# A change to a kernel

A Trainium2 kernel in Tile for eight cores. Each change is traced through the code before it is run; then its result is given, and at the end why.

## The inputs

From the reference program:

~~~python
kernel_name = 'mk_seq_preln_d1_jaxref_r8_cb554c'
~~~

The reference program's inputs, by name, type and shape, before any split over the cores:

~~~text
L0_attn_x: bfloat16 [4, 1024, 256]
L0_attn_W_attn: bfloat16 [256, 576]
L0_attn_W_out: bfloat16 [1024, 256]
L0_attn_b_out: bfloat16 [256]
L0_ffn_W_base: bfloat16 [256, 256]
L0_ffn_b_base: bfloat16 [256]
L0_ffn_A_s: bfloat16 [256, 16]
L0_ffn_B_s: bfloat16 [16, 256]
L0_ffn_A_r: bfloat16 [6, 256, 16]
L0_ffn_B_r: bfloat16 [6, 16, 256]
L0_ffn_W_router: bfloat16 [256, 6]
L0_ffn_b_router: bfloat16 [6]
~~~

## The kernel

This version passes the check below.

~~~python
from contextlib import ExitStack
import numpy as np
import ml_dtypes
import concourse.bass as bass
import concourse.tile as tile
from concourse import mybir
BF = mybir.dt.bfloat16
FH = mybir.dt.float16
F32 = mybir.dt.float32
U32 = mybir.dt.uint32
AF = mybir.ActivationFunctionType
OP = mybir.AluOpType
ET = mybir.EngineType
GROUPS = [list(range(8))]
LO, HI = 1e-28, 1e28
EPS = 1e-5
def input_shard_spec():
    return {"L0_attn_x": (("core_a", "core_b"), None, None)}
def _tables():
    pos = np.arange(1024, dtype=np.float64)
    inv = 1.0 / 10000.0 ** (np.arange(0, 16, 2, dtype=np.float64) / 16)
    ang = np.concatenate([pos[:, None] * inv, pos[:, None] * inv], axis=1).T
    sgn = np.where(np.arange(16) < 8, -1.0, 1.0)[:, None]
    c, s = np.cos(ang), np.sin(ang) * sgn
    tk = np.tile(np.concatenate([c, s, c, s], axis=0), (2, 1))
    tq = 0.25 * np.tile(np.concatenate([c, c, s, s], axis=0), (2, 1))
    tk = tk.reshape(128, 2, 512).transpose(1, 0, 2)
    tq = tq.reshape(128, 2, 512).transpose(1, 0, 2)
    return tk.astype(np.float16), tq.astype(np.float16)
def kernel(tc: tile.TileContext, ins: dict, outs: list) -> None:
    nc = tc.nc
    out = outs[0]
    x = ins["L0_attn_x"]
    tk_np, tq_np = _tables()
    tk_d = nc.inline_tensor(np.ascontiguousarray(tk_np), name="tk_tab")
    tq_d = nc.inline_tensor(np.ascontiguousarray(tq_np), name="tq_tab")
    idh_d = nc.inline_tensor(np.eye(128, dtype=np.float16), name="idh_tab")
    idb_d = nc.inline_tensor(np.eye(128, dtype=ml_dtypes.bfloat16), name="idb_tab")
    pid = nc.sync.partition_id()
    half = nc.sync.snap(pid % 2)
    other = nc.sync.snap(1 - half)
    with ExitStack() as es:
        cpool = es.enter_context(tc.sbuf_pool(name="const", bufs=1))
        wk = es.enter_context(tc.sbuf_pool(name="work", bufs=2))
        ppool = es.enter_context(tc.sbuf_pool(name="pp", bufs=14))
        ps_s = es.enter_context(tc.psum_pool(name="ps_s", bufs=2))
        ps_a = es.enter_context(tc.psum_pool(name="ps_a", bufs=1))
        ps_m = es.enter_context(tc.psum_pool(name="ps_m", bufs=2))
        nc.scalar.preload_act_table_set("natural_log_exp_and_others")
        x_sb = cpool.tile([128, 8, 256], BF, name="x_sb")
        tk = cpool.tile([128, 2, 512], FH, name="tk")
        tq = cpool.tile([128, 512], FH, name="tq")
        def load_x(a, b, h_, off):
            nc.sync.dma_start(out=x_sb[:, a:b, :], in_=x[0, bass.ds(h_ * 512 + off * 128, (b - a) * 128), :].rearrange("(t p) d -> p t d", p=128))
        wat = cpool.tile([128, 2, 576], BF, name="wat")
        wat_src = ins["L0_attn_W_attn"].rearrange("(c p) n -> p c n", p=128)
        nc.scalar.dma_start(out=wat[:, :, 0:320], in_=wat_src[:, :, 0:320])
        identh = cpool.tile([128, 128], FH, name="identh")
        nc.scalar.dma_start(out=identh[:], in_=idh_d[:, :])
        load_x(0, 2, half, 0)
        load_x(2, 4, half, 2)
        nc.sync.dma_start(out=tk[:, 0:1, :], in_=tk_d[bass.ds(half, 1), :, :].rearrange("o p n -> p o n"))
        nc.sync.dma_start(out=tq[:].unsqueeze(1), in_=tq_d[bass.ds(half, 1), :, :].rearrange("o p n -> p o n"))
        load_x(4, 8, other, 0)
        nc.sync.dma_start(out=tk[:, 1:2, :], in_=tk_d[bass.ds(other, 1), :, :].rearrange("o p n -> p o n"))
        nc.sync.dma_start(out=wat[:, :, 320:576], in_=wat_src[:, :, 320:576])
        ident = cpool.tile([128, 128], BF, name="ident")
        nc.sync.dma_start(out=ident[:], in_=idb_d[:, :])
        wout = cpool.tile([128, 2, 4, 256], BF, name="wout")
        wo_src = ins["L0_attn_W_out"].rearrange("(a j i e) n -> a j e i n", a=2, j=2, i=4)
        for gp in range(2):
            for j in range(2):
                nc.sync.dma_start(out=wout[64 * j:64 * j + 64, gp, :, :], in_=wo_src[gp, j])
        bo_bc = cpool.tile([128, 256], BF, name="bo_bc")
        nc.sync.dma_start(out=bo_bc[:], in_=ins["L0_attn_b_out"][:].unsqueeze(0).to_broadcast([128, 256]))
        bb_bc = cpool.tile([128, 256], BF, name="bb_bc")
        nc.sync.dma_start(out=bb_bc[:], in_=ins["L0_ffn_b_base"][:].unsqueeze(0).to_broadcast([128, 256]))
        br_bc = cpool.tile([128, 6], BF, name="br_bc")
        nc.sync.dma_start(out=br_bc[:], in_=ins["L0_ffn_b_router"][:].unsqueeze(0).to_broadcast([128, 6]))
        wbase = cpool.tile([128, 2, 256], BF, name="wbase")
        nc.sync.dma_start(out=wbase[:], in_=ins["L0_ffn_W_base"].rearrange("(c p) n -> p c n", p=128))
        acat = cpool.tile([128, 2, 120], BF, name="acat")
        bcat = cpool.tile([112, 256], BF, name="bcat")
        for c in range(2):
            nc.sync.dma_start(out=acat[:, c, 0:16], in_=ins["L0_ffn_A_s"][c * 128:(c + 1) * 128, :])
            nc.sync.dma_start(
                out=acat[:, c, 16:112].rearrange("p (e r) -> p e r", e=6),
                in_=ins["L0_ffn_A_r"][:, c * 128:(c + 1) * 128, :].rearrange("e p r -> p e r"))
            nc.sync.dma_start(out=acat[:, c, 112:118], in_=ins["L0_ffn_W_router"][c * 128:(c + 1) * 128, :])
        nc.sync.dma_start(out=bcat[0:16, :], in_=ins["L0_ffn_B_s"][:, :])
        nc.sync.dma_start(out=bcat[16:112, :], in_=ins["L0_ffn_B_r"].rearrange("e r d -> (e r) d"))
        zw = cpool.tile([128, 512], BF, name="zw")
        epst = cpool.tile([128, 2], F32, name="epst")
        negh = cpool.tile([128, 1], F32, name="negh")
        iota6 = cpool.tile([128, 6], F32, name="iota6")
        ones32 = cpool.tile([128, 128], F32, name="ones32")
        V_sb = cpool.tile([128, 8, 4, 65], BF, name="V_sb")
        lgs = [cpool.tile([128, 8], F32, name=f"lg{i}") for i in range(2)]
        w7s = [cpool.tile([128, 7], F32, name=f"w7{i}") for i in range(2)]
        wq = cpool.tile([128, 2, 4, 4, 2, 16], BF, name="wq")
        wkk = cpool.tile([128, 2, 4, 2, 16], BF, name="wkk")
        wqx = cpool.tile([128, 2, 4, 4, 4, 16], BF, name="wqx")
        wkx = cpool.tile([128, 2, 4, 4, 16], BF, name="wkx")
        KT = [cpool.tile([128, 1024], FH, name=f"KT{g}") for g in range(2)]
        QT = [cpool.tile([128, 4, 512], FH, name=f"QT{g}") for g in range(2)]
        xT = cpool.tile([128, 2, 1024], FH, name="xT")
        xn = cpool.tile([128, 8, 256], FH, name="xn")
        st = cpool.tile([128, 8, 6], F32, name="st")
        mv = cpool.tile([128, 8, 2], F32, name="mv")
        rstd = cpool.tile([128, 8], F32, name="rstd")
        nb = cpool.tile([128, 8], F32, name="nb")
        xb = cpool.tile([128, 4, 256], F32, name="xb")
        rall = cpool.tile([128, 4, 2, 2, 4], F32, name="rall")
        every = cpool.tile([128, 4, 8, 256], BF, name="every")
        ov = out.rearrange("b (h q p) d -> q p (b h) d", h=2, q=4)
        tkf = tk[:].rearrange("p a b -> p (a b)")
        def w_q(gp, c, i):
            return wqx[:, c, i, 2 * gp:2 * gp + 2, :, :].rearrange("p g b d -> p (g b d)")
        def w_k(gp, c):
            return wkx[:, c, 2 * gp:2 * gp + 2, :, :].rearrange("p g b d -> p (g b d)")
        def prep_k(c):
            ks = wat[:, c, 256:320].rearrange("p (g d) -> p g d", g=4)
            for b in range(2):
                nc.vector.tensor_copy(wkx[:, c, :, 2 * b, :], ks)
                nc.vector.tensor_copy(wkx[:, c, :, 2 * b + 1, 0:8], ks[:, :, 8:16])
                nc.vector.tensor_copy(wkx[:, c, :, 2 * b + 1, 8:16], ks[:, :, 0:8])
        def prep_q(eng, gp, c):
            qs = wat[:, c, 0:256].rearrange("p (g i d) -> p i g d", g=4, i=4)[:, :, 2 * gp:2 * gp + 2, :]
            gs = slice(2 * gp, 2 * gp + 2)
            for b in range(2):
                eng(wqx[:, c, :, gs, b, :], qs)
                eng(wqx[:, c, :, gs, 2 + b, 0:8], qs[:, :, :, 8:16])
                eng(wqx[:, c, :, gs, 2 + b, 8:16], qs[:, :, :, 0:8])
        def q_mm(gp, qc, pool, tag):
            pq = pool.tile([128, 4, 128], F32, name="pq", tag=tag)
            for i in range(4):
                for c in range(2):
                    nc.tensor.matmul(pq[:, i, :], lhsT=w_q(gp, c, i), rhs=xT[:, c, qc * 128:(qc + 1) * 128], start=(c == 0), stop=(c == 1))
            return pq
        def q_mul(pq, dst, qc):
            nc.vector.tensor_tensor(out=dst[:, :, qc * 128:(qc + 1) * 128], in0=pq[:],
                                    in1=tq[:, qc * 128:(qc + 1) * 128].unsqueeze(1).to_broadcast([128, 4, 128]), op=OP.mult)
        def q_chunk(gp, qc, dst=None):
            q_mul(q_mm(gp, qc, ps_m, "m"), dst or QT[gp], qc)
        def k_mm(gp, t0, n):
            w = n * 128
            pk = ps_m.tile([128, 512], F32, name="pk", tag="m")
            for c in range(2):
                nc.tensor.matmul(pk[:, 0:w], lhsT=w_k(gp, c), rhs=xT[:, c, t0 * 128:t0 * 128 + w], start=(c == 0), stop=(c == 1))
            return pk
        def k_mul(pk, dst, t0, n):
            w = n * 128
            nc.vector.tensor_tensor(out=dst[:, t0 * 128:t0 * 128 + w], in0=pk[:, 0:w], in1=tkf[:, t0 * 128:t0 * 128 + w], op=OP.mult)
        def k_chunk(gp, t0, n, dst=None):
            k_mul(k_mm(gp, t0, n), dst or KT[gp], t0, n)
        def v_chunk(t):
            pv = ps_m.tile([128, 2, 256], F32, name="pv", tag="m")
            for j in range(2):
                for c in range(2):
                    nc.tensor.matmul(pv[:, j, :], lhsT=xT[:, c, (t + j) * 128:(t + j + 1) * 128], rhs=wat[:, c, 320:576],
                                     start=(c == 0), stop=(c == 1))
            nc.vector.tensor_copy(V_sb[:, t:t + 2, :, 0:64], pv[:].rearrange("p j (g e) -> p j g e", g=4))
        def bn(t):
            nc.vector.bn_stats(st[:, t, :], x_sb[:, t, :])
            nc.vector.bn_aggr(mv[:, t, :], st[:, t, :])
        def rst(a, b):
            nc.scalar.activation(rstd[:, a:b], mv[:, a:b, 1], AF.Ln, bias=epst[:, 0:1])
            nc.scalar.activation(rstd[:, a:b], rstd[:, a:b], AF.Exp, scale=-0.5)
        def xn_dve(t):
            nc.vector.tensor_scalar(out=xn[:, t, :], in0=x_sb[:, t, :], scalar1=mv[:, t, 0:1], scalar2=rstd[:, t:t + 1],
                                    op0=OP.subtract, op1=OP.mult)
        def xn_pool(a, b):
            for t in range(a, b):
                nc.gpsimd.tensor_scalar(out=nb[:, t:t + 1], in0=mv[:, t, 0:1], scalar1=rstd[:, t:t + 1], scalar2=-1.0,
                                        op0=OP.mult, op1=OP.mult)
                nc.gpsimd.tensor_scalar(out=xn[:, t, :], in0=x_sb[:, t, :], scalar1=rstd[:, t:t + 1], scalar2=nb[:, t:t + 1],
                                        op0=OP.mult, op1=OP.add)
        def tr_x(t, n):
            pt = ps_m.tile([128, 2, 2, 128], FH, name="pt", tag="m")
            for k in range(n):
                for c in range(2):
                    nc.tensor.transpose(pt[:, c, k, :], xn[:, t + k, c * 128:(c + 1) * 128], identh[:])
            return pt
        def cp_x(eng, pt, t, n):
            eng(xT[:, :, t * 128:(t + n) * 128], pt[:, :, 0:n, :].rearrange("p c k q -> p c k q"))
        def scores(u):
            qc, gp, kt = u
            s = ps_s.tile([128, 2, 512], F32, name="s", tag="s")
            for j in range(2):
                nc.tensor.matmul(s[:, j, :], lhsT=KT[gp][64 * j:64 * j + 64, kt * 128:(kt + 1) * 128],
                                 rhs=QT[gp][64 * j:64 * j + 64, :, qc * 128:(qc + 1) * 128], start=True, stop=True)
            return s
        def expo(s):
            p = ppool.tile([128, 2, 4, 128], BF, name="p")
            nc.scalar.activation(p[:].rearrange("p j i q -> p j (i q)"), s[:], AF.Exp)
            return p
        def pv_mm(acc, p, u):
            qc, gp, kt = u
            for j in range(2):
                for i in range(4):
                    nc.tensor.matmul(acc[:, j, i * 65:(i + 1) * 65], lhsT=p[:, j, i, :], rhs=V_sb[:, kt, 2 * gp + j, :],
                                     start=(kt == 0 and i == 0), stop=(kt == 7 and i == 3), skip_group_check=True)
        def evac(acc, qc, gp):
            av = acc[:, :, 0:260].rearrange("p j (i e) -> p j i e", i=4)
            r = rall[:, qc, gp, :, :]
            nc.vector.reciprocal(r, av[:, :, :, 64])
            ctx = wk.tile([128, 4, 2, 64], BF, name="ctx", tag="ctx")
            nc.vector.tensor_tensor(out=ctx[:].rearrange("p i j e -> p j i e"), in0=av[:, :, :, 0:64],
                                    in1=r.unsqueeze(3).to_broadcast([128, 2, 4, 64]), op=OP.mult)
            return ctx
        def ctx_t(ctx):
            pc = ps_m.tile([128, 4, 128], BF, name="pc", tag="m")
            for i in range(4):
                nc.tensor.transpose(pc[:, i, :], ctx[:, i, :, :].rearrange("p j e -> p (j e)"), ident[:])
            ctxT = wk.tile([128, 4, 128], BF, name="ctxT", tag="ctxT", bufs=4)
            nc.vector.tensor_copy(ctxT[:], pc[:])
            return ctxT
        def tail(qc, cts, last, post):
            po = ps_m.tile([128, 256], F32, name="po", tag="m")
            for b in range(8):
                nc.tensor.matmul(po[:], lhsT=cts[b // 4][:, b % 4, :], rhs=wout[:, b // 4, b % 4, :], start=(b == 0), stop=(b == 7))
            h = wk.tile([128, 256], F32, name="h")
            hc = wk.tile([128, 256], BF, name="hc")
            rs = wk.tile([128, 1], F32, name="rs")
            s2 = wk.tile([128, 6], F32, name="s2")
            m2 = wk.tile([128, 2], F32, name="m2")
            nc.vector.tensor_tensor(out=h[:], in0=po[:], in1=xb[:, qc, :], op=OP.add)
            nc.vector.bn_stats(s2[:], h[:])
            nc.vector.bn_aggr(m2[:], s2[:])
            yield
            nc.vector.tensor_scalar(out=hc[:], in0=h[:], scalar1=m2[:, 0:1], scalar2=None, op0=OP.subtract)
            if last:
                nc.scalar.activation(rs[:], m2[:, 1:2], AF.Ln, bias=epst[:, 0:1])
                nc.scalar.activation(rs[:], rs[:], AF.Exp, scale=-0.5)
            else:
                ve = wk.tile([128, 1], F32, name="ve")
                nc.gpsimd.tensor_scalar(out=ve[:], in0=m2[:, 1:2], scalar1=1.0, scalar2=EPS, op0=OP.mult, op1=OP.add)
                nc.gpsimd.tensor_tensor(out=rs[:], in0=ve[:], in1=negh[:], op=OP.pow)
            h2 = wk.tile([128, 256], F32, name="h2")
            nc.gpsimd.tensor_tensor(out=h2[:], in0=h[:], in1=bb_bc[:], op=OP.add)
            yield
            px = ps_m.tile([128, 2, 128], BF, name="px", tag="m")
            for c in range(2):
                nc.tensor.transpose(px[:, c, :], hc[:, c * 128:(c + 1) * 128], ident[:])
            xt2 = wk.tile([128, 2, 128], BF, name="xt2")
            nc.vector.tensor_copy(xt2[:], px[:])
            yield
            ph = ps_m.tile([128, 120], F32, name="ph", tag="m")
            for c in range(2):
                nc.tensor.matmul(ph[:, 0:118], lhsT=xt2[:, c, :], rhs=acat[:, c, 0:118], start=(c == 0), stop=(c == 1))
            pf = ps_m.tile([128, 256], F32, name="pf", tag="m")
            for c in range(2):
                nc.tensor.matmul(pf[:], lhsT=xt2[:, c, :], rhs=wbase[:, c, :], start=(c == 0), stop=False)
            lg, w7 = lgs[qc % 2], w7s[qc % 2]
            nc.vector.scalar_tensor_tensor(out=lg[:, 0:6], in0=ph[:, 112:118], scalar=rs[:], in1=br_bc[:], op0=OP.mult, op1=OP.add)
            m8 = wk.tile([128, 8], F32, name="m8")
            nc.vector.max(m8[:], lg[:])
            d6 = wk.tile([128, 6], F32, name="d6")
            nc.vector.tensor_scalar(out=d6[:], in0=lg[:, 0:6], scalar1=m8[:, 0:1], scalar2=None, op0=OP.subtract)
            i8 = wk.tile([128, 8], U32, name="i8")
            nc.vector.max_index(i8[:], m8[:], lg[:])
            f2 = wk.tile([128, 2], F32, name="f2")
            nc.vector.tensor_copy(f2[:], i8[:, 0:2])
            oh = wk.tile([128, 6], F32, name="oh")
            nc.vector.tensor_scalar(out=oh[:], in0=iota6[:], scalar1=f2[:, 0:1], scalar2=None, op0=OP.is_equal)
            oh2 = wk.tile([128, 6], F32, name="oh2")
            nc.vector.scalar_tensor_tensor(out=oh2[:], in0=iota6[:], scalar=f2[:, 1:2], in1=oh[:], op0=OP.is_equal, op1=OP.add)
            yield
            e6 = wk.tile([128, 6], F32, name="e6")
            se = wk.tile([128, 1], F32, name="se")
            nc.scalar.activation(e6[:], d6[:], AF.Exp, accum_out=se[:])
            yield
            rse = wk.tile([128, 1], F32, name="rse")
            nc.vector.reciprocal(rse[:], se[:])
            nc.vector.scalar_tensor_tensor(out=w7[:, 1:7], in0=e6[:], scalar=rse[:], in1=oh2[:], op0=OP.mult, op1=OP.mult)
            hw = wk.tile([128, 112], BF, name="hw")
            nc.vector.tensor_tensor(out=hw[:].rearrange("p (e r) -> p e r", e=7), in0=ph[:, 0:112].rearrange("p (e r) -> p e r", e=7),
                                    in1=w7[:].unsqueeze(2).to_broadcast([128, 7, 16]), op=OP.mult)
            yield
            pw = ps_m.tile([128, 128], BF, name="pw", tag="m")
            nc.tensor.transpose(pw[0:112, :], hw[:], ident[:])
            hwT = wk.tile([112, 128], BF, name="hwT")
            nc.vector.tensor_copy(hwT[:], pw[0:112, :])
            yield
            nc.tensor.matmul(pf[:], lhsT=hwT[:], rhs=bcat[:], start=False, stop=True)
            mine = wk.tile([128, 256], BF, name="mine")
            nc.vector.scalar_tensor_tensor(out=mine[:], in0=pf[:], scalar=rs[:], in1=h2[:], op0=OP.mult, op1=OP.add)
            yield
            post(mine)
        def gather(qc, mine):
            ev = every[:, qc, :, :]
            with tc.collective(replica_groups=GROUPS, shared_outs=[ev], sems=1) as cc:
                (recv,) = cc.sems
                cc.remote_dma_broadcast_einops(ev, mine[:], remote_sem=recv, repeat="R p f -> S p R f")
                cc.wait_inc(recv, 16, acquire=[ev])
        def store(qc):
            nc.sync.dma_start(out=ov[qc], in_=every[:, qc, :, :])
        with tc.manual_schedule(engines={ET.PE, ET.Activation, ET.DVE, ET.Pool}):
            nc.vector.memset(zw[:], 0.0)
            nc.vector.memset(epst[:, 0:1], EPS)
            nc.vector.memset(negh[:], -0.5)
            for j in range(6):
                nc.vector.memset(iota6[:, j:j + 1], float(j))
            nc.gpsimd.memset(V_sb[:, :, :, 64:65], 1.0)
            for i in range(2):
                nc.vector.memset(lgs[i][:, 6:8], -3.0e38)
                nc.vector.memset(w7s[i][:, 0:1], 1.0)
            nc.vector.memset(ones32[:], 1.0)
            wps = ps_m.tile([128, 512], F32, name="wps", tag="m")
            for _ in range(11):
                nc.tensor.matmul(wps[:], lhsT=zw[:, 0:128], rhs=zw[:], start=True, stop=True)
            prep_k(0)
            prep_k(1)
            prep_q(nc.gpsimd.tensor_copy, 0, 0)
            prep_q(nc.gpsimd.tensor_copy, 0, 1)
            bn(0)
            bn(1)
            rst(0, 1)
            rst(1, 2)
            xn_dve(0)
            pt0 = tr_x(0, 1)
            cp_x(nc.scalar.copy, pt0, 0, 1)
            xn_dve(1)
            pt1 = tr_x(1, 1)
            cp_x(nc.scalar.copy, pt1, 1, 1)
            bn(2)
            bn(3)
            rst(2, 4)
            prep_q(nc.gpsimd.tensor_copy, 1, 0)
            xn_pool(2, 4)
            prep_q(nc.gpsimd.tensor_copy, 1, 1)
            pk = k_mm(0, 0, 1)
            pq = q_mm(0, 0, ps_s, "s")
            k_mul(pk, KT[0], 0, 1)
            pk = k_mm(0, 1, 1)
            q_mul(pq, QT[0], 0)
            k_mul(pk, KT[0], 1, 1)
            units = [(0, gp, 2 * a + b) for a in range(4) for gp in range(2) for b in range(2)]
            pvorder = [0, 1, 4, 5, 8, 9, 12, 13, 2, 3, 6, 7, 10, 11, 14, 15] + list(range(16, 64))
            units += [(qc, gp, kt) for qc in range(1, 4) for gp in range(2) for kt in range(8)]
            S, P = {}, {}
            ps_s.tile([128, 2, 512], F32, name="spad", tag="s") if False else None
            S[0] = scores(units[0])
            S[1] = scores(units[1])
            k_chunk(1, 0, 2)
            pt2 = tr_x(2, 2)
            cp_x(nc.vector.tensor_copy, pt2, 2, 2)
            q_chunk(1, 0)
            k_chunk(0, 2, 2)
            pts = {}
            before = {
                1: [lambda: bn(4), lambda: bn(5)],
                2: [lambda: v_chunk(0), lambda: bn(6), lambda: bn(7)],
                3: [lambda: rst(4, 8), lambda: xn_pool(4, 8), lambda: v_chunk(2)],
                4: [lambda: k_chunk(1, 2, 2)],
                5: [lambda: pts.update(a=tr_x(4, 2)), lambda: cp_x(nc.vector.tensor_copy, pts["a"], 4, 2)],
                6: [lambda: k_chunk(0, 4, 2)],
                7: [lambda: pts.update(b=tr_x(6, 2)), lambda: cp_x(nc.vector.tensor_copy, pts["b"], 6, 2)],
                8: [lambda: k_chunk(1, 4, 4)],
                9: [lambda: k_chunk(0, 6, 2)],
                10: [lambda: v_chunk(4)],
                11: [lambda: v_chunk(6)],
                12: [lambda: q_chunk(0, 1)],
                14: [lambda: q_chunk(1, 1)],
                16: [lambda: q_chunk(0, 2)],
                17: [lambda: q_chunk(1, 2)],
                18: [lambda: q_chunk(0, 3)],
                19: [lambda: q_chunk(1, 3)],
            }
            vready = {0: 3, 1: 3, 2: 4, 3: 4, 4: 11, 5: 11, 6: 12, 7: 12}
            for qc in range(4):
                nc.gpsimd.tensor_tensor(out=xb[:, qc, :], in0=x_sb[:, qc, :], in1=bo_bc[:], op=OP.add)
            tasks = []
            ctxs, cts = {}, {}
            state = {"hold": 0, "acc": None}
            def post(qc):
                def f(mine):
                    gather(qc, mine)
                    store(qc)
                return f
            def close(qc, gp):
                ctxs[gp] = evac(state["acc"], qc, gp)
                state["acc"] = None
                def run():
                    yield
                    cts[qc, gp] = ctx_t(ctxs[gp])
                    yield
                    if gp == 1:
                        yield from tail(qc, [cts[qc, 0], cts[qc, 1]], qc == 3, post(qc))
                tasks.append(run())
            def try_pv(u):
                if state["hold"] > 0 or not pvorder:
                    return False
                k = pvorder[0]
                if k not in P or (k < 16 and u < vready[units[k][2]]):
                    return False
                pvorder.pop(0)
                qc, gp, kt = units[k]
                if kt == 0:
                    state["acc"] = ps_a.tile([128, 2, 512], F32, name="acc", tag="acc")
                pv_mm(state["acc"], P.pop(k), units[k])
                if kt == 7:
                    close(qc, gp)
                    state["hold"] = 2
                return True
            def step_tasks():
                for t in list(tasks):
                    try:
                        next(t)
                    except StopIteration:
                        tasks.remove(t)
            for u in range(64):
                P[u] = expo(S.pop(u))
                for f in before.get(u, []):
                    f()
                if u + 2 < 64:
                    S[u + 2] = scores(units[u + 2])
                if state["hold"] > 0:
                    state["hold"] -= 1
                if try_pv(u) and len(P) > 1:
                    try_pv(u)
                step_tasks()
            while pvorder or tasks:
                state["hold"] = 0
                while try_pv(99):
                    pass
                step_tasks()
~~~

## The check

Each version is built for the chip and then run in the instruction-level simulator with its race detector on. The run must end, and the outputs must be finite and agree with the reference within bounds. A version can fail by a data race, a semaphore race, a deadlock, NaN or inf, wrong values, a read of memory that it has not written, or a refusal by the build. The simulator fills memory that was never written with NaN and refuses most reads of bytes that still belong to an earlier tile. Tile gives a tile its slot at its first write; tiles of one tag take their slots in the order in which the code first writes them, while other ready work may be reordered; a deadlock over slots is found when the kernel is built. The race detector takes semaphore waits and drains, with what follows from them, as order. Queue order serves between TensorE's matmuls and transposes, except in the row-tile case below; on another engine it does not order a compute instruction's write after an earlier compute instruction's read, whatever the distance. It also counts as data races, when nothing orders them, two engines on one PSUM bank and 32-partition quadrant, reads included; two matmuls from different row tiles of one tiling mode into one bank and quadrant; and two Pool instructions in which different Q7 cores both read or both write the same 16 partitions, the cores being counted from each operand's start partition. A wait on an engine's compute instruction covers its earlier compute instructions. Most reads of SBUF or PSUM bytes last written under another tensor's name are refused, padding included.

## Change 1, to the kernel above

~~~diff
--- before.py
+++ after.py
@@ -22,10 +22,8 @@
     ang = np.concatenate([pos[:, None] * inv, pos[:, None] * inv], axis=1).T
     sgn = np.where(np.arange(16) < 8, -1.0, 1.0)[:, None]
     c, s = np.cos(ang), np.sin(ang) * sgn
-    tk = np.tile(np.concatenate([c, s, c, s], axis=0), (2, 1))
-    tq = 0.25 * np.tile(np.concatenate([c, c, s, s], axis=0), (2, 1))
-    tk = tk.reshape(128, 2, 512).transpose(1, 0, 2)
-    tq = tq.reshape(128, 2, 512).transpose(1, 0, 2)
+    tk = np.tile(np.concatenate([c, c, s, s], axis=0), (2, 1)).reshape(128, 2, 512).transpose(1, 0, 2)
+    tq = 0.25 * np.tile(np.concatenate([c, s], axis=0), (4, 1)).reshape(128, 2, 512).transpose(1, 0, 2)
     return tk.astype(np.float16), tq.astype(np.float16)
 def kernel(tc: tile.TileContext, ins: dict, outs: list) -> None:
     nc = tc.nc
@@ -97,12 +95,11 @@
         V_sb = cpool.tile([128, 8, 4, 65], BF, name="V_sb")
         lgs = [cpool.tile([128, 8], F32, name=f"lg{i}") for i in range(2)]
         w7s = [cpool.tile([128, 7], F32, name=f"w7{i}") for i in range(2)]
-        wq = cpool.tile([128, 2, 4, 4, 2, 16], BF, name="wq")
-        wkk = cpool.tile([128, 2, 4, 2, 16], BF, name="wkk")
-        wqx = cpool.tile([128, 2, 4, 4, 4, 16], BF, name="wqx")
-        wkx = cpool.tile([128, 2, 4, 4, 16], BF, name="wkx")
+        wqx = cpool.tile([128, 2, 4, 4, 2, 16], BF, name="wqx")
+        wkx = cpool.tile([128, 2, 4, 2, 2, 16], BF, name="wkx")
         KT = [cpool.tile([128, 1024], FH, name=f"KT{g}") for g in range(2)]
         QT = [cpool.tile([128, 4, 512], FH, name=f"QT{g}") for g in range(2)]
+        QS = cpool.tile([128, 4, 512], FH, name="QS")
         xT = cpool.tile([128, 2, 1024], FH, name="xT")
         xn = cpool.tile([128, 8, 256], FH, name="xn")
         st = cpool.tile([128, 8, 6], F32, name="st")
@@ -113,46 +110,50 @@
         rall = cpool.tile([128, 4, 2, 2, 4], F32, name="rall")
         every = cpool.tile([128, 4, 8, 256], BF, name="every")
         ov = out.rearrange("b (h q p) d -> q p (b h) d", h=2, q=4)
-        tkf = tk[:].rearrange("p a b -> p (a b)")
-        def w_q(gp, c, i):
-            return wqx[:, c, i, 2 * gp:2 * gp + 2, :, :].rearrange("p g b d -> p (g b d)")
-        def w_k(gp, c):
-            return wkx[:, c, 2 * gp:2 * gp + 2, :, :].rearrange("p g b d -> p (g b d)")
+        tkf = tk[:].rearrange("p h n -> p (h n)")
         def prep_k(c):
             ks = wat[:, c, 256:320].rearrange("p (g d) -> p g d", g=4)
             for b in range(2):
-                nc.vector.tensor_copy(wkx[:, c, :, 2 * b, :], ks)
-                nc.vector.tensor_copy(wkx[:, c, :, 2 * b + 1, 0:8], ks[:, :, 8:16])
-                nc.vector.tensor_copy(wkx[:, c, :, 2 * b + 1, 8:16], ks[:, :, 0:8])
-        def prep_q(eng, gp, c):
-            qs = wat[:, c, 0:256].rearrange("p (g i d) -> p i g d", g=4, i=4)[:, :, 2 * gp:2 * gp + 2, :]
-            gs = slice(2 * gp, 2 * gp + 2)
-            for b in range(2):
-                eng(wqx[:, c, :, gs, b, :], qs)
-                eng(wqx[:, c, :, gs, 2 + b, 0:8], qs[:, :, :, 8:16])
-                eng(wqx[:, c, :, gs, 2 + b, 8:16], qs[:, :, :, 0:8])
+                nc.vector.tensor_copy(wkx[:, c, :, 0, b, :], ks)
+                nc.vector.tensor_copy(wkx[:, c, :, 1, b, 0:8], ks[:, :, 8:16])
+                nc.vector.tensor_copy(wkx[:, c, :, 1, b, 8:16], ks[:, :, 0:8])
+        def prep_q(eng, c):
+            qs = wat[:, c, 0:256].rearrange("p (g i d) -> p i g d", g=4, i=4)
+            eng(wqx[:, c, :, :, 0, :], qs)
+            eng(wqx[:, c, :, :, 1, 0:8], qs[:, :, :, 8:16])
+            eng(wqx[:, c, :, :, 1, 8:16], qs[:, :, :, 0:8])
         def q_mm(gp, qc, pool, tag):
             pq = pool.tile([128, 4, 128], F32, name="pq", tag=tag)
             for i in range(4):
                 for c in range(2):
-                    nc.tensor.matmul(pq[:, i, :], lhsT=w_q(gp, c, i), rhs=xT[:, c, qc * 128:(qc + 1) * 128], start=(c == 0), stop=(c == 1))
+                    if gp is None:
+                        w = wqx[:, c, i, :, :, :].rearrange("p g b d -> p (g b d)")
+                    else:
+                        w = wqx[:, c, i, 2 * gp:2 * gp + 2, :, :].rearrange("p g b d -> p g (b d)").unsqueeze(2).to_broadcast([128, 2, 2, 32])
+                    nc.tensor.matmul(pq[:, i, :], lhsT=w, rhs=xT[:, c, qc * 128:(qc + 1) * 128], start=(c == 0), stop=(c == 1))
             return pq
         def q_mul(pq, dst, qc):
             nc.vector.tensor_tensor(out=dst[:, :, qc * 128:(qc + 1) * 128], in0=pq[:],
                                     in1=tq[:, qc * 128:(qc + 1) * 128].unsqueeze(1).to_broadcast([128, 4, 128]), op=OP.mult)
-        def q_chunk(gp, qc, dst=None):
-            q_mul(q_mm(gp, qc, ps_m, "m"), dst or QT[gp], qc)
+        def q_chunk(gp, qc):
+            q_mul(q_mm(gp, qc, ps_m, "m"), QT[gp], qc)
+        def q_stage(qc):
+            q_mul(q_mm(None, qc, ps_m, "m"), QS, qc)
+            for g in range(4):
+                for b in range(2):
+                    r = 64 * (g % 2) + 32 * b
+                    nc.sync.dma_start(out=QT[g // 2][r:r + 32, :, qc * 128:(qc + 1) * 128], in_=QS[32 * g:32 * g + 32, :, qc * 128:(qc + 1) * 128])
         def k_mm(gp, t0, n):
-            w = n * 128
             pk = ps_m.tile([128, 512], F32, name="pk", tag="m")
             for c in range(2):
-                nc.tensor.matmul(pk[:, 0:w], lhsT=w_k(gp, c), rhs=xT[:, c, t0 * 128:t0 * 128 + w], start=(c == 0), stop=(c == 1))
+                nc.tensor.matmul(pk[:, 0:n * 128], lhsT=wkx[:, c, 2 * gp:2 * gp + 2, :, :, :].rearrange("p g b r d -> p (g b r d)"),
+                                 rhs=xT[:, c, t0 * 128:(t0 + n) * 128], start=(c == 0), stop=(c == 1))
             return pk
-        def k_mul(pk, dst, t0, n):
-            w = n * 128
-            nc.vector.tensor_tensor(out=dst[:, t0 * 128:t0 * 128 + w], in0=pk[:, 0:w], in1=tkf[:, t0 * 128:t0 * 128 + w], op=OP.mult)
-        def k_chunk(gp, t0, n, dst=None):
-            k_mul(k_mm(gp, t0, n), dst or KT[gp], t0, n)
+        def k_mul(pk, gp, t0, n):
+            w = slice(t0 * 128, (t0 + n) * 128)
+            nc.vector.tensor_tensor(out=KT[gp][:, w], in0=pk[:, 0:n * 128], in1=tkf[:, w], op=OP.mult)
+        def k_chunk(gp, t0, n):
+            k_mul(k_mm(gp, t0, n), gp, t0, n)
         def v_chunk(t):
             pv = ps_m.tile([128, 2, 256], F32, name="pv", tag="m")
             for j in range(2):
@@ -187,8 +188,9 @@
             qc, gp, kt = u
             s = ps_s.tile([128, 2, 512], F32, name="s", tag="s")
             for j in range(2):
-                nc.tensor.matmul(s[:, j, :], lhsT=KT[gp][64 * j:64 * j + 64, kt * 128:(kt + 1) * 128],
-                                 rhs=QT[gp][64 * j:64 * j + 64, :, qc * 128:(qc + 1) * 128], start=True, stop=True)
+                r = 64 * j
+                nc.tensor.matmul(s[:, j, :], lhsT=KT[gp][r:r + 64, kt * 128:(kt + 1) * 128],
+                                 rhs=QT[gp][r:r + 64, :, qc * 128:(qc + 1) * 128], start=True, stop=True)
             return s
         def expo(s):
             p = ppool.tile([128, 2, 4, 128], BF, name="p")
@@ -219,6 +221,8 @@
             po = ps_m.tile([128, 256], F32, name="po", tag="m")
             for b in range(8):
                 nc.tensor.matmul(po[:], lhsT=cts[b // 4][:, b % 4, :], rhs=wout[:, b // 4, b % 4, :], start=(b == 0), stop=(b == 7))
+                if b == 3:
+                    yield
             h = wk.tile([128, 256], F32, name="h")
             hc = wk.tile([128, 256], BF, name="hc")
             rs = wk.tile([128, 1], F32, name="rs")
@@ -248,9 +252,6 @@
             ph = ps_m.tile([128, 120], F32, name="ph", tag="m")
             for c in range(2):
                 nc.tensor.matmul(ph[:, 0:118], lhsT=xt2[:, c, :], rhs=acat[:, c, 0:118], start=(c == 0), stop=(c == 1))
-            pf = ps_m.tile([128, 256], F32, name="pf", tag="m")
-            for c in range(2):
-                nc.tensor.matmul(pf[:], lhsT=xt2[:, c, :], rhs=wbase[:, c, :], start=(c == 0), stop=False)
             lg, w7 = lgs[qc % 2], w7s[qc % 2]
             nc.vector.scalar_tensor_tensor(out=lg[:, 0:6], in0=ph[:, 112:118], scalar=rs[:], in1=br_bc[:], op0=OP.mult, op1=OP.add)
             m8 = wk.tile([128, 8], F32, name="m8")
@@ -282,6 +283,9 @@
             hwT = wk.tile([112, 128], BF, name="hwT")
             nc.vector.tensor_copy(hwT[:], pw[0:112, :])
             yield
+            pf = ps_m.tile([128, 256], F32, name="pf", tag="m")
+            for c in range(2):
+                nc.tensor.matmul(pf[:], lhsT=xt2[:, c, :], rhs=wbase[:, c, :], start=(c == 0), stop=False)
             nc.tensor.matmul(pf[:], lhsT=hwT[:], rhs=bcat[:], start=False, stop=True)
             mine = wk.tile([128, 256], BF, name="mine")
             nc.vector.scalar_tensor_tensor(out=mine[:], in0=pf[:], scalar=rs[:], in1=h2[:], op0=OP.mult, op1=OP.add)
@@ -311,8 +315,8 @@
                 nc.tensor.matmul(wps[:], lhsT=zw[:, 0:128], rhs=zw[:], start=True, stop=True)
             prep_k(0)
             prep_k(1)
-            prep_q(nc.gpsimd.tensor_copy, 0, 0)
-            prep_q(nc.gpsimd.tensor_copy, 0, 1)
+            prep_q(nc.gpsimd.tensor_copy, 0)
+            prep_q(nc.gpsimd.tensor_copy, 1)
             bn(0)
             bn(1)
             rst(0, 1)
@@ -326,48 +330,45 @@
             bn(2)
             bn(3)
             rst(2, 4)
-            prep_q(nc.gpsimd.tensor_copy, 1, 0)
-            xn_pool(2, 4)
-            prep_q(nc.gpsimd.tensor_copy, 1, 1)
             pk = k_mm(0, 0, 1)
-            pq = q_mm(0, 0, ps_s, "s")
-            k_mul(pk, KT[0], 0, 1)
+            pq = q_mm(0, 0, ps_a, "acc")
+            k_mul(pk, 0, 0, 1)
             pk = k_mm(0, 1, 1)
             q_mul(pq, QT[0], 0)
-            k_mul(pk, KT[0], 1, 1)
+            k_mul(pk, 0, 1, 1)
+            pk = k_mm(1, 0, 2)
+            pq = q_mm(1, 0, ps_a, "acc")
             units = [(0, gp, 2 * a + b) for a in range(4) for gp in range(2) for b in range(2)]
             pvorder = [0, 1, 4, 5, 8, 9, 12, 13, 2, 3, 6, 7, 10, 11, 14, 15] + list(range(16, 64))
             units += [(qc, gp, kt) for qc in range(1, 4) for gp in range(2) for kt in range(8)]
             S, P = {}, {}
-            ps_s.tile([128, 2, 512], F32, name="spad", tag="s") if False else None
             S[0] = scores(units[0])
             S[1] = scores(units[1])
-            k_chunk(1, 0, 2)
+            xn_dve(2)
+            xn_dve(3)
+            k_mul(pk, 1, 0, 2)
+            q_mul(pq, QT[1], 0)
             pt2 = tr_x(2, 2)
             cp_x(nc.vector.tensor_copy, pt2, 2, 2)
-            q_chunk(1, 0)
             k_chunk(0, 2, 2)
             pts = {}
-            before = {
-                1: [lambda: bn(4), lambda: bn(5)],
-                2: [lambda: v_chunk(0), lambda: bn(6), lambda: bn(7)],
-                3: [lambda: rst(4, 8), lambda: xn_pool(4, 8), lambda: v_chunk(2)],
-                4: [lambda: k_chunk(1, 2, 2)],
-                5: [lambda: pts.update(a=tr_x(4, 2)), lambda: cp_x(nc.vector.tensor_copy, pts["a"], 4, 2)],
-                6: [lambda: k_chunk(0, 4, 2)],
+            after = {
+                0: [lambda: bn(4), lambda: bn(5)],
+                1: [lambda: bn(6), lambda: bn(7), lambda: k_chunk(1, 2, 2)],
+                2: [lambda: v_chunk(0)],
+                3: [lambda: rst(4, 8), lambda: xn_pool(6, 8), lambda: xn_dve(4), lambda: xn_dve(5)],
+                4: [lambda: pts.update(a=tr_x(4, 2)), lambda: cp_x(nc.vector.tensor_copy, pts["a"], 4, 2)],
+                5: [lambda: k_chunk(0, 4, 2)],
+                6: [lambda: k_chunk(1, 4, 2), lambda: v_chunk(2)],
                 7: [lambda: pts.update(b=tr_x(6, 2)), lambda: cp_x(nc.vector.tensor_copy, pts["b"], 6, 2)],
-                8: [lambda: k_chunk(1, 4, 4)],
-                9: [lambda: k_chunk(0, 6, 2)],
+                8: [lambda: k_chunk(0, 6, 2)],
+                9: [lambda: k_chunk(1, 6, 2), lambda: q_stage(1)],
                 10: [lambda: v_chunk(4)],
                 11: [lambda: v_chunk(6)],
-                12: [lambda: q_chunk(0, 1)],
-                14: [lambda: q_chunk(1, 1)],
-                16: [lambda: q_chunk(0, 2)],
-                17: [lambda: q_chunk(1, 2)],
-                18: [lambda: q_chunk(0, 3)],
-                19: [lambda: q_chunk(1, 3)],
+                13: [lambda: q_stage(2)],
+                17: [lambda: q_stage(3)],
             }
-            vready = {0: 3, 1: 3, 2: 4, 3: 4, 4: 11, 5: 11, 6: 12, 7: 12}
+            vready = {0: 3, 1: 3, 2: 7, 3: 7, 4: 11, 5: 11, 6: 12, 7: 12}
             for qc in range(4):
                 nc.gpsimd.tensor_tensor(out=xb[:, qc, :], in0=x_sb[:, qc, :], in1=bo_bc[:], op=OP.add)
             tasks = []
@@ -411,8 +412,6 @@
                         tasks.remove(t)
             for u in range(64):
                 P[u] = expo(S.pop(u))
-                for f in before.get(u, []):
-                    f()
                 if u + 2 < 64:
                     S[u + 2] = scores(units[u + 2])
                 if state["hold"] > 0:
@@ -420,6 +419,8 @@
                 if try_pv(u) and len(P) > 1:
                     try_pv(u)
                 step_tasks()
+                for f in after.get(u, []):
+                    f()
             while pvorder or tasks:
                 state["hold"] = 0
                 while try_pv(99):
~~~

### Trace

1. The hunks, in order.
 - `_tables`: `tk` rows become [c,c,s,s] twice and `tq` rows 0.25·[c,s] four times.
 - Tiles: `wq` and `wkk` go, `wqx` and `wkx` take new shapes, `QS` [128,4,512] fp16 is added.
 - `w_q` and `w_k` go. `prep_k`, `prep_q`, `q_mm`, `k_mm` and `k_mul` are rewritten. `q_stage` adds DVE writes to `QS` and eight SP DMAs into `QT`.
 - `scores`: only names change.
 - `tail`: a `yield` inside the `po` group, and `pf` moves after `hwT`.
 - Preamble: `pq` goes to tag "acc"; `xn_dve(2)` and `xn_dve(3)` replace `xn_pool(2, 4)`.
 - Loop: `before` becomes `after`, run at the end of a trip, with a new `vready`.

2. Does the rotary product survive? `prep_k` writes `wkx[:, c, :, 0, b, :]` plain and `wkx[:, c, :, 1, b, ...]` rotated, so each group has 64 rows k,k,k',k'. With `tk` this gives kc,kc,k's,k's. The Q weight per group is 32 rows q,q', repeated by `to_broadcast([128, 2, 2, 32])`, and `tq` gives qc,q's,qc,q's. The contraction is kc·qc + kc·q's + k's·qc + k's·q's = (kc+k's)(qc+q's). The old layout gave the same four terms with the roles exchanged. The names in `k_mm`'s "p g b r d" differ from the storage meaning, but flattening keeps memory order: 2·2·2·16 = 128 columns. Values agree.

3. Is `q_stage` laid out alike? With `gp` None the weight is flat 4·2·16 = 128 columns, 32 rows per group g, and `tq` repeats every 32 rows, so it fits. The DMA sends `QS[32 * g:32 * g + 32, ...]` to rows r = 64·(g%2)+32·b of `QT[g // 2]`. For g=0, rows 0–31 and 32–63 of `QT[0]`; for g=3, rows 64–95 and 96–127 of `QT[1]`. All 128 rows of both tiles are covered for that qc. Both sides are [32,4,128] fp16, with no cast, so the SP queue may carry them.

4. Are the staged reads ordered? `q_stage(1)` is traced after u=9, and the first scores for qc=1 are units[16], traced at u=14. `q_stage(2)` follows u=13 against u=30; `q_stage(3)` follows u=17 against u=46. Each `QS` slice has one writer and its own columns. The DVE→DMA and DMA→PE dependencies are tile accesses, for which Tile makes the semaphores.

5. Is the broadcast stationary operand legal? Its pattern is partition, then [32,2],[0,2],[1,32]: one partition dim and three free dims, 128 elements, within the 4-D operand pattern that the Trainium skill's SBUF page describes. Dim 0 steps one row. `pq[:, i, :]` has 128 partitions to match. A repeated address is a read only. The Trainium skill does not say whether the builder demands a flat stationary shape; this stays the least supported access, with no printed line against it.

6. Does the copy's shape hold? `prep_q` takes out `wqx[:, c, :, :, 0, :]` as p,4,4,16 and in `qs` as p,i,g,d, both with three free dims; the rotated halves have 8 in place of 16. All Pool operands start at partition 0, so core ownership does not shift between instructions. Both c are prepared before any `q_mm`.

7. K readiness, with hooks now at the end of a trip. Before the loop: KT[0] 0–3, KT[1] 0–1, QT[0] and QT[1] qc 0.
 - u=4 traces units[6]=(0,1,2); `k_chunk(1, 2, 2)` ran after u=1.
 - u=6 traces (0,0,4); `k_chunk(0, 4, 2)` ran after u=5, and xT 4–5 after u=4.
 - u=8 traces (0,1,4); its chunk ran after u=6.
 - u=10 traces (0,0,6); its chunk ran after u=8, xT 6–7 after u=7.
 - u=12 traces (0,1,6); its chunk ran after u=9.
 Nothing is read before its write.

8. Normalisation: `bn(4)`–`bn(7)` run after u=0 and u=1, `rst(4, 8)` after u=3, then `xn` 6–7 on Pool and 4–5 on DVE, ahead of `tr_x(4, 2)` and `tr_x(6, 2)`. `xn_dve(2)` follows `rst(2, 4)`.

9. V readiness: `v_chunk(2)` runs after u=6 and `vready` for kt 2,3 is 7. `v_chunk(4)` after u=10 meets 11, `v_chunk(6)` after u=11 meets 12, and `v_chunk(0)` after u=2 meets 3.

10. PSUM banks: `ps_s` 2·2, `ps_a` 1·2, `ps_m` 2·1, in all 8 as before. Tag "acc": the first `pq` is read by `q_mul(pq, QT[0], 0)` before the second is written. The second is read by `q_mul(pq, QT[1], 0)` before the loop, and the first `acc` is written at u=3. No cycle there. The four i groups of `pq` share a bank, but each finishes before the next `start`, which clears bits and not data.

11. Preamble tag "m": `k_mm(1, 0, 2)` takes the slot of pk(0,0,1), whose `k_mul` came earlier. It stays open over two `scores`, and `k_mul(pk, 1, 0, 2)` precedes `tr_x(2, 2)`. No third tile is asked for in between.

12. Can the new `yield` with `po` open starve tag "m"? Running PV: u=3 does 0,1; u=7 does 4,5; u=11 does 8,9; u=12 does 12; u=13 does 13 and closes (0,0). Then u=15 to 18 do two each, and 15 closes (0,1) at u=18. Its task does `pc` at 19, `po` first half at 20, second half at 21, `px` at 23, `ph` from 24, `hw` at 26, `pw` at 27, `pf` at 28. At 20–21 no other task lives and the hooks have ended at 17. (1,0) closes at u=24; its `pc` at 25 takes the second slot beside the open `ph` and is freed by the `ctxT` copy.

13. Middle and last trips: from there PV lags by one, so (1,1) closes at 32 with `po` at 34–35 and `ph` 38–40; (2,0) closes at 40 with `pc` at 41, after `ph` is released. (2,1) closes at 48, (3,0) at 56 while `ph` from 54 ends at 56. (3,1) closes in the drain loop, alone. `po` and `ph` are never open together, and moving `pf` later lowers the pressure.

14. `ppool`: the largest P is eight at u=11, under 14. SBUF: `QS` adds 4096 bytes, while `wq`, `wkk`, `wqx`, `wkx` give back 2048+512+2048+512 = 5120. Space shrinks.

15. Row tiles: `scores` j=0 and j=1 still go to separate banks of `s`. The split `po` group has full 128-row operands, and its bank receives no other tile's matmul between the halves, so its has_written bits stay set.

16. No fault was found. The riskiest new access is the step-0 stationary operand of step 5, supported by its matching 128-column count but by no line on the builder's shape check. The staged `QT` rows are closed by the placement of `q_stage(1)` after u=9 against scores at u=14. The forecast is a pass, with a build refusal as the main residue.

Verdict before the run: it passes the check (chance of passing: 82 in 100).

### Result

The version was refused by the build.

~~~text
AssertionError: matmul: the stationary operand (lhsT) lowers to [[1024, 128], [32, 2], [0, 2], [1, 32]], which must be a [K, M] pattern with exactly one free dimension (got 4 dims including the partition dim); slice or rearrange lhsT so its free dims merge (the compiler back end: "RHS AP can only have one free dimension")
~~~

## Trying a fix

The message is about `lhsT`: [[1024, 128], [32, 2], [0, 2], [1, 32]] must have one free dimension. Of these, 1024 is the row of the new `wqx` (2·4·4·2·16 elements), 32 the step between groups, and 0 the repeat. The change set this off with `.unsqueeze(2).to_broadcast([128, 2, 2, 32])` in `q_mm`, reached first by `q_mm(0, 0, ps_a, "acc")`. Step 5 judged that operand by the general operand pattern, but the builder wants it flat, and a step of 0 cannot merge. A repair has to store the repeat: per group q,q',q,q' in adjacent columns. Widening `wqx` itself would leave the `gp is None` slice with two free dims, so a second tile is needed. That arm and the flattened `wkx` are contiguous already; `q_mm(1, 0, ps_a, "acc")` is mended by the same line.

~~~diff
--- before.py
+++ after.py
@@ -97,4 +97,5 @@
         w7s = [cpool.tile([128, 7], F32, name=f"w7{i}") for i in range(2)]
         wqx = cpool.tile([128, 2, 4, 4, 2, 16], BF, name="wqx")
+        wqd = cpool.tile([128, 2, 4, 4, 2, 32], BF, name="wqd")
         wkx = cpool.tile([128, 2, 4, 2, 2, 16], BF, name="wkx")
         KT = [cpool.tile([128, 1024], FH, name=f"KT{g}") for g in range(2)]
@@ -123,4 +124,6 @@
             eng(wqx[:, c, :, :, 1, 0:8], qs[:, :, :, 8:16])
             eng(wqx[:, c, :, :, 1, 8:16], qs[:, :, :, 0:8])
+            for b in range(2):
+                eng(wqd[:, c, :, :, b, :], wqx[:, c, :, :, :, :].rearrange("p i g b d -> p i g (b d)"))
         def q_mm(gp, qc, pool, tag):
             pq = pool.tile([128, 4, 128], F32, name="pq", tag=tag)
@@ -130,5 +133,5 @@
                         w = wqx[:, c, i, :, :, :].rearrange("p g b d -> p (g b d)")
                     else:
-                        w = wqx[:, c, i, 2 * gp:2 * gp + 2, :, :].rearrange("p g b d -> p g (b d)").unsqueeze(2).to_broadcast([128, 2, 2, 32])
+                        w = wqd[:, c, i, 2 * gp:2 * gp + 2, :, :].rearrange("p g b d -> p (g b d)")
                     nc.tensor.matmul(pq[:, i, :], lhsT=w, rhs=xT[:, c, qc * 128:(qc + 1) * 128], start=(c == 0), stop=(c == 1))
             return pq
~~~

The slice of `wqd` is 2·2·32 = 128 adjacent columns, one free dimension, in the row order that `tq` and `KT` expect. The four added Pool copies read what Pool wrote, with every operand starting at partition 0 and Tile's waits between them. `wqd` takes 4096 bytes per partition, a modest addition. The refusal came early in the build, so a fault in `q_stage`, the slots or the moved hooks could still be hidden; none shows in the code. Chance of passing: 82 in 100.

The patched version passed the check.

The run confirms that the stored repeat in `wqd` is accepted and that the outputs agree; the patched version was not run on a chip. The patch cures the fault for the check and adds no wait beyond the data's own. It gives up the storage-free repeat for 4096 bytes per partition and four Pool copies. No other printed operand needs the mend. The try says that a repair has to store the repeat in the weights, which is too strong: `q_stage` already uses flat weights and repeats the rows by DMA into `QT`, and chunk 0 could be built so too. The second tile is one repair, not the only one. The hunks of the change passed only together, so none is proven alone.

## Why change 1 failed

The deciding rule is the one in the builder's message, which quotes the compiler back end for it: a matmul's stationary operand is a [K, M] pattern with exactly one free dimension, which is narrower than the general limit on an operand's dims. Before the change `w_q` flattened `wqx` memory in which the repeat over b was already stored, so each weight slice was one run of 128 adjacent elements.

On a chip. The build refuses this version, so no program exists and nothing reaches a chip.

The trace in hindsight. Step 5 went wrong. It wrote the access's dims rightly, then passed it as "within the 4-D operand pattern that the Trainium skill's SBUF page describes". A general limit on operands was taken as sufficient for the stationary one, though the step itself called this the least supported access, and step 16 relied on the 128-column count.

The printed code gave a warning. The old `w_q` and `w_k`, the new `k_mm` and the `gp is None` branch all flatten the weights to one free dimension; among the weight slices of `q_mm` and `k_mm`, only this expression keeps three.

Step 14 also miscounts: the new `wkx` holds 2·4·2·2·16 = 512 elements, 1024 bytes, the same as before. The bytes returned are 2048+512+2048 = 4608, not 5120. Against 4096 for `QS`, the declared sizes, which count the never written `wq` and `wkk`, shrink by 512 bytes in the failing version; with `wqd` the patched version declares 3584 bytes per partition more than the kernel before the change.

To carry over. When a change replaces a flattened matmul stationary operand with a broadcast view, write out its [step, count] pairs and check that the free dims merge into one; a step-0 repeat between larger blocks does not, even when the column count is right.
